# A change to a kernel

A Trainium2 kernel in raw Bass. Each change is traced through the code before it is run; then its result is given, and at the end why.

## The inputs

From the reference program:

~~~python
kernel_name = 'mk_seq_postln_d1_jaxref_r4_720aa2'
~~~

The reference program's inputs, by name, type and shape:

~~~text
L0_attn_x: float32 [8, 512, 256]
L0_attn_Wqkv: float32 [768, 256]
L0_attn_bqkv: float32 [768]
L0_attn_Wout: float32 [256, 256]
L0_attn_bout: float32 [256]
L0_attn_Wimp: float32 [1, 256]
L0_attn_bimp: float32 [1]
L0_attn_Walpha: float32 [16, 256]
L0_attn_balpha: float32 [16]
L0_attn_spike_threshold: float32 []
L0_attn_log_k: float32 [16]
L0_attn_qk_scale: float32 []
L0_ffn_ln1_g: float32 [256]
L0_ffn_ln1_b: float32 [256]
L0_ffn_ln2_g: float32 [256]
L0_ffn_ln2_b: float32 [256]
L0_ffn_Wq: float32 [256, 256]
L0_ffn_Wk: float32 [256, 256]
L0_ffn_Wv: float32 [256, 256]
L0_ffn_Wo: float32 [256, 256]
L0_ffn_Wg: float32 [256, 8]
L0_ffn_W1: float32 [8, 256, 1024]
L0_ffn_b1: float32 [8, 1024]
L0_ffn_W2: float32 [8, 1024, 256]
L0_ffn_b2: float32 [8, 256]
~~~

## The kernel

This version passes the check below. Parts that the changes do not touch are left out, as marked.

~~~python
from contextlib import ExitStack
from math import exp, factorial, log
import concourse.bass as bass
from concourse import mybir
ALU = mybir.AluOpType
ACT = mybir.ActivationFunctionType
AX = mybir.AxisListType
F32 = mybir.dt.float32
F16 = mybir.dt.float16
BF16 = mybir.dt.bfloat16
P = 128
EPS = 1e-5
MASKED = 1e30
LOG_OFFSET = 0.8916015625
LOG_SHIFT = -31.3262757157778
LOG_GAIN = exp(LOG_SHIFT)
ROOT_SHIFT = 5.930873622256664
ROOT_GAIN = -0.0019921336708390485
SQUARE_FLOOR = (log(1.0 + 1e-6 + LOG_OFFSET) + ROOT_SHIFT) ** 2
SINH = [1.0 / factorial(2 * k + 1) for k in range(8)]
def build(nc, a, out):
    x_d = a["L0_attn_x"]
    B, T, C = x_d.shape
    H = a["L0_attn_log_k"].shape[0]
    D = C // H
    E, _, F = a["L0_ffn_W1"].shape
    NT = T // P
    N = B * NT
    CH = C // P
    FC = F // P
    HPC = H // CH
    G = 4
    NG = H // G
    R3 = 3 * D
    QKW = 2 * C
    VAI = C + H + 1
    WCOL = QKW + VAI
    W = [P * (i + 1) for i in range(NT)]
    OFF = {3: 0, 2: 512, 0: 896, 1: 1024}
    SW = sum(W)
    REGIONS = [[3], [2, 0], [1]]
# ... lines 42 to 44 left out
    ROWS = 2 * P
    SLOTS = N + E - 1
    x2_d = nc.dram_tensor("x2_scratch", [B, P, NT, C], F32, kind="Internal").ap()
    BLOCKS = 2 * SLOTS
    SCALE = 128.0
    PER_E = CH * F
    PIECE = F
    WPIECES = 2 * E * PER_E // PIECE
    wp_d = nc.dram_tensor("weight_planes", [4, P, E * PER_E], F16, kind="Internal").ap()
    xm_d = nc.dram_tensor("rows_scratch", [N, P, C], F32, kind="Internal").ap()
    yr_d = nc.dram_tensor("results_scratch", [2 * N + BLOCKS, P, C], F32, kind="Internal").ap()
    with ExitStack() as top:
        def sem(name):
            return top.enter_context(nc.semaphore(name))
        def sb(ctx, name, shape, dt=F32):
            return ctx.enter_context(nc.sbuf_tensor(name, shape, dt))
        X = sb(top, "X", [P, N, C])
# ... lines 62 to 64 left out
        mis = top.enter_context(nc.psum_tensor("misc", [P, 512], F32))
        setup_pool = sem("setup_pool")
        passed = sem("passed")
        with ExitStack() as ctx:
            SUB = 4
            GROUPS = B * NG
            HEADS = B * H
            PERIOD = SUB * H
            STGS = 4
            LOADS = 16 * 2 * 6
            NPT = 5
            NXL = 2
            NYZ = 6
            SHIFT = 64.0
            POS = {0: (0, 0), 1: (512, 0), 3: (896, 384), 2: (1024, 0)}
            WT = sb(ctx, "WT", [P, CH, WCOL])
            WOT = sb(ctx, "WOT", [P, CH, C])
# ... lines 82 to 89 left out
            XI = sb(ctx, "XI", [P, NT, C])
            XR = sb(ctx, "XRa", [P, NT, C])
            xT = sb(ctx, "xT", [P, CH, T])
            QK = sb(ctx, "QK", [P, NT, QKW])
            SQ = sb(ctx, "SQ", [P, NT, 2 * H, D])
            HY = SQ
            QE = XI
            AI = sb(ctx, "AI", [P, 2, NT, H + 1])
# ... lines 98 to 103 left out
            QF = sb(ctx, "QFa", [P, 2, T])
            HI = sb(ctx, "HI", [P, 2, T], F16)
            LO = sb(ctx, "LO", [P, 2, T], F16)
            SST = sb(ctx, "SST", [P, STGS, 2, 2, T], F16)
            SMV = sb(ctx, "SMV", [P, STGS, 2, T], F16)
            VS = sb(ctx, "VSa", [P, 2, NT, H, 32])
            XL = sb(ctx, "XL", [P, NXL, SW])
            YZ = sb(ctx, "YZ", [P, NYZ, SW])
            PT = sb(ctx, "PTa", [P, NPT, SW])
            DG = sb(ctx, "DG", [P, 2, NT, P], F16)
            mn = sb(ctx, "mn", [P, 2, NT])
            yT = sb(ctx, "yTa", [P, T])
            Y = sb(ctx, "Y", [P, 2, NT, C])
            YT = xT
# ... lines 118 to 122 left out
            mP = [ctx.enter_context(nc.psum_tensor(f"mP{i}", [P, 512], F32)) for i in range(2)]
            SeP = [ctx.enter_context(nc.psum_tensor(f"SeP{i}", [P, 512], F32)) for i in range(2)]
            tP = [ctx.enter_context(nc.psum_tensor(f"tPa{i}", [P, 512], F32)) for i in range(2)]
            avP = ctx.enter_context(nc.psum_tensor("avP", [P, 512], F32))
            planes_d = nc.dram_tensor("planes_a_scratch", [2, 2, 4 * CH, P, T], F16, kind="Internal").ap()
            WL = PT[:, :, :].rearrange("p g w -> p (g w)")
            WQR = WL[:, 0:6 * C].rearrange("p (r c) -> p r c", r=6)
            WOR = WL[:, 6 * C:8 * C].rearrange("p (r c) -> p r c", r=2)
            WAR = WL[:, 8 * C:9 * C]
# ... lines 132 to 143 left out
                def _(sp):
                    sp.dma_start(WQR, a["L0_attn_Wqkv"].rearrange("(r p) c -> p r c", p=P)).then_inc(a_w_loaded, 16)
                    sp.dma_start(WOR, a["L0_attn_Wout"].rearrange("(r p) c -> p r c", p=P)).then_inc(a_w_loaded, 16)
                    sp.dma_start(WAR[0:H, :], a["L0_attn_Walpha"]).then_inc(a_w_loaded, 16)
                    sp.dma_start(WAR[H:H + 1, :], a["L0_attn_Wimp"]).then_inc(a_w_loaded, 16)
                    sp.dma_start(XI[:, :, :], x_t[0]).then_inc(x_loaded, 16)
# ... lines 150 to 207 left out
                    def chain(ins):
                        step[0] += 1
                        ins.then_inc(dve_a0, 1)
                        dve.wait_ge(dve_a0, step[0])
# ... lines 212 to 270 left out
            PIECES = [("x", 0, -72), ("x", 1, -69), ("q", 0, -66), ("q", 1, -63), ("q", 2, -60), ("q", 3, -57), ("a", 0, -54),
# ... lines 272 to 274 left out
            UNIT = {"e": 0, "k": CH, "h": 2 * CH}
            BEGIN = -84
            END = PERIOD * (B - 1) + 160
            def at_batch(n, offset):
                d = n - offset
                return d // PERIOD if d % PERIOD == 0 and 0 <= d // PERIOD < B else None
            def at_group(n, offset):
                d = n - offset
                return d // (SUB * G) if d % (SUB * G) == 0 and 0 <= d // (SUB * G) < GROUPS else None
            def at_pair(n, offset):
                d = n - offset
                return d // (2 * SUB) if d % (2 * SUB) == 0 and 0 <= d // (2 * SUB) < HEADS // 2 else None
            def at_norm(n, early, late):
                b = at_batch(n, late)
                if b is not None and b + 3 < B:
                    return b
                b = at_batch(n, early)
                return b if b is not None and b + 3 >= B else None
# ... lines 293 to 302 left out
            def pieces(n, delay, kinds):
                return [(kind, i, at_batch(n - delay, offset)) for kind, i, offset in PIECES
                        if kind in kinds and at_batch(n - delay, offset) is not None]
            with nc.Block() as block:
# ... lines 307 to 460 left out
                    def op(h, o, lo, hi):
                        if o % 2 == 0:
                            return SST[:, (h // 2) % STGS, o // 2, h % 2, lo:hi]
                        return SMV[:, (h // 2) % STGS, o // 2, lo:hi]
                    def value_rows(i, b, r):
                        for k in range(CH):
                            mm = pe.matmul(mis[:, r * C:(r + 1) * C], xT[:, k, (2 * i + r) * P:(2 * i + r + 1) * P],
                                           WT[:, k, QKW:QKW + C], start=(k == 0), stop=(k == CH - 1))
                        return mm
                    def output_rows(i, b, r):
                        for k in range(CH):
                            mm = pe.matmul(mis[:, r * C:(r + 1) * C], YT[:, k, (2 * i + r) * P:(2 * i + r + 1) * P],
                                           WOT[:, k, :], start=(k == 0), stop=(k == CH - 1))
                        return mm
# ... lines 475 to 585 left out
                def _(dve):
                    step = [0]
                    def chain(ins):
                        step[0] += 1
                        ins.then_inc(dve_a, 1)
                        dve.wait_ge(dve_a, step[0])
                    SS, A, MK, G1, R2, Q = (st[:, k, :] for k in (0, 2, 3, 4, 5, 6))
                    al = st[:, 8, 0:NT * (H + 1)].rearrange("p (i h) -> p i h", i=NT)
                    def by_tile(w):
                        return w.rearrange("p (i h) -> p i h", i=NT)
                    for n in range(BEGIN, END):
# ... lines 597 to 686 left out
                        for kind, i, b in pieces(n, 3, "w"):
                            dve.wait_ge(pb_out, nth[kind, i, b] + 1)
                            if i == 0 and b >= 1:
                                dve.wait_ge(rn_ready, b)
# ... lines 691 to 765 left out
        LG = sb(top, "LG", [P, N, E])
        gcol = sb(top, "gcol", [P, 4, CH])
        with ExitStack() as ctx:
            NP = H // 2
            TP = 2 * NT
            PAIRS = B * NP
            GROUPS = B * NG
            TILES = PAIRS * TP
            LAG = 4 * TP
            DEPTH = 64 + R3
            AUG = DEPTH + 2
            RING = 3
            HALF = NP // 2
            HALVES = 2 * B
            LOADS = 16 * 12
            SHIFT = 256.0
            RT = NT // 2
            WQ = sb(ctx, "WQ", [P, CH, 3 * C])
            WO = sb(ctx, "WO", [P, CH, C])
            WG = sb(ctx, "WG", [P, CH, E])
            XN = sb(ctx, "XN", [P, NT, C])
            hT = sb(ctx, "hT", [P, 2, CH, T])
            QF = sb(ctx, "QF", [P, 2 * CH, T])
            HI = sb(ctx, "HIb", [P, 2 * CH, T], F16)
            LO = sb(ctx, "LOb", [P, 2 * CH, T], F16)
            STQ = sb(ctx, "STQ", [P, RING, 2, HALF, T], F16)
            STK = sb(ctx, "STK", [P, RING, HALF, T], F16)
            VS = sb(ctx, "VS", [P, 2, NT * H * (D + 1) + 16])
            VV = VS[:, :, 0:NT * H * (D + 1)].rearrange("p s (r d) -> p s r d", d=D + 1)
            PT = sb(ctx, "PT", [P, 4, 2, NT, T])
            NM = sb(ctx, "NM", [P, 2, 2 * TP])
            NMR = sb(ctx, "NMR", [2 * TP, 2, 2, P], F16)
            nmf = sb(ctx, "nmf", [2 * TP, P])
            yT = sb(ctx, "yT", [P, T])
            Y = sb(ctx, "Yb", [P, 2, NT, C])
            rin = sb(ctx, "rinb", [P, NT, G])
            YT = sb(ctx, "YTb", [P, CH, T])
            X2 = sb(ctx, "X2", [P, NT, C])
            RS = sb(ctx, "RS", [P, NT, C])
            WST = X[:, 0:4, :].rearrange("p n c -> p (n c)")
            WHI = X[:, 4:6, :].rearrange("p n c -> p (n c)").bitcast(F16)
            WLO = X[:, 6:8, :].rearrange("p n c -> p (n c)").bitcast(F16)
# ... lines 808 to 811 left out
            shift_d = nc.dram_tensor("shift_scratch", [2, 2, 2 * TP, P], F16, kind="Internal").ap()
            planes_d = nc.dram_tensor("planes_scratch", [2, 2, 2 * CH, P, T], F16, kind="Internal").ap()
            sP = [ctx.enter_context(nc.psum_tensor(f"sP{i}", [P, 512], F32)) for i in range(2)]
            tP = [ctx.enter_context(nc.psum_tensor(f"tP{i}", [P, 512], F32)) for i in range(3)]
            avP = ctx.enter_context(nc.psum_tensor("avPb", [P, 512], F32))
            bank = [mis, ctx.enter_context(nc.psum_tensor("bankb", [P, 512], F32))]
            b_loaded = sem("b_loaded")
            b_set = sem("b_set")
            stg_set = sem("stg_set")
# ... lines 821 to 829 left out
            bank_full = sem("bank_full")
            bank_out = sem("bank_out")
            bhi = sem("bhi")
            blo = sem("blo")
            pl_stored = sem("pl_stored")
            staged = [sem(f"staged{i}") for i in range(RING)]
            s_full = sem("s_full")
            max_done = sem("max_done")
# ... lines 838 to 855 left out
            dve_b = sem("dve_b")
            def slot(step, t):
                return TP * step + t
            BEGIN = slot(-15, 0)
            END = slot(NP * (B - 1) + 26, 0)
            def at_batch(n, step, t):
                d = n - slot(step, t)
                b = d // (NP * TP)
                return b if d % (NP * TP) == 0 and 0 <= b < B else None
            def at_group(n, step, t):
                d = n - slot(step, t)
                g = d // (2 * TP)
                return g if d % (2 * TP) == 0 and 0 <= g < GROUPS else None
            def at_half(n, step, t):
                d = n - slot(step, t)
                k = d // (HALF * TP)
                return k if d % (HALF * TP) == 0 and 0 <= k < HALVES else None
            def at_piece(n, t):
                d = n - slot(NP + 25, t)
                return d // 9 if d % 9 == 0 and 0 <= d // 9 < WPIECES else None
            def piece_of(k):
                c, half = k // 2, k % 2
                e, at = c % E, (c % E) * PER_E + half * PIECE
                if c < E:
                    return a["L0_ffn_W1"][e].rearrange("(k p) f -> p k f", p=P)[:, half:half + 1, :], 0, at
                rows = FC // 2
                return a["L0_ffn_W2"][e].rearrange("(k p) c -> p k c", p=P)[:, rows * half:rows * (half + 1), :], 2, at
            USES = [("h", 0, -11, 0), ("h", 1, -11, 4), ("q", 0, -8, 1), ("q", 1, -8, 5), ("q", 2, -7, 1), ("q", 3, -7, 5),
                    ("v", 0, -2, 0), ("v", 1, -2, 4), ("y", 0, 18, 2), ("y", 1, 18, 6), ("w", 0, 19, 4), ("w", 1, 20, 0),
                    ("m", 0, 23, 0), ("m", 1, 23, 4), ("l", 0, 24, 7)]
            nth = {}
            for n in range(BEGIN, END):
                for kind, i, step, t in USES:
                    b = at_batch(n, step, t)
# ... lines 890 to 892 left out
            with nc.Block() as block:
                @block.sync
                def _(sp):
# ... lines 896 to 898 left out
                    for n, name in enumerate(["ln1_g", "ln1_b", "ln2_g", "ln2_b"]):
                        sp.dma_start(gcol[:, n, :], a["L0_ffn_" + name].rearrange("(k p) -> p k", p=P),
                                     allow_slow_non_contiguous=True).then_inc(b_loaded, 16)
                    sp.dma_start(WO[:, :, :], a["L0_ffn_Wo"].rearrange("(k p) c -> p k c", p=P)).then_inc(b_loaded, 16)
                    sp.dma_start(WG[:, :, :], a["L0_ffn_Wg"].rearrange("(k p) c -> p k c", p=P)).then_inc(b_loaded, 16)
                    for n in range(BEGIN, END):
                        k = at_piece(n, 0)
                        if k is not None:
                            if k == 0:
                                sp.wait_ge(stored_m, 32)
                                sp.wait_ge(bank_full, nth["m", 1, 1] + 1)
                            else:
                                sp.wait_ge(w_low, k)
# ... lines 912 to 920 left out
                        if g is not None:
# ... lines 922 to 927 left out
                            for par in range(2):
                                sp.dma_start(STQ[DEPTH:AUG, g // 2 % RING, par, p0:p0 + 2, :],
                                             shift_d[g % 2, :, TP * par:TP * par + TP, :].rearrange("r (q i) t -> r q (i t)", q=2)).then_inc(shifted[g % 2], 16)
                        b = at_batch(n, -6, 0)
                        if b is not None:
                            if b >= 2:
                                for k in (2 * b - 4, 2 * b - 3):
                                    sp.wait_ge(staged[k % RING], LOADS * (k // RING + 1))
                            sp.wait_ge(blo, 4 * b + 4)
                            sp.dma_start(planes_d[b % 2, 0].rearrange("u p t -> p u t"), HI[:, :, :]).then_inc(pl_stored, 16)
                            sp.dma_start(planes_d[b % 2, 1].rearrange("u p t -> p u t"), LO[:, :, :]).then_inc(pl_stored, 16)
                        k = at_half(n, -3, 1)
                        if k is not None:
                            b = k // 2
                            if k == 0:
                                sp.wait_ge(stg_set, 4)
                            sp.wait_ge(pl_stored, 32 * b + 32)
                            if k >= RING:
                                sp.wait_ge(t_full, HALF * TP * (k - RING + 1))
                            for par in range(2):
                                for jj, planes in [(0, (0, 0)), (1, (0, 1)), (2, (1, 0))]:
                                    dst = 64 * par + D * jj
                                    q, key = [planes_d[b % 2, planes[qk], CH * qk + k % 2].rearrange("(hh r d) t -> r d hh t", r=2, d=D)[par]
                                              for qk in range(2)]
                                    sp.dma_start(STQ[dst:dst + D, k % RING, par, :, :], q).then_inc(staged[k % RING], 16)
                                    sp.dma_start(STK[dst:dst + D, k % RING, :, :], key).then_inc(staged[k % RING], 16)
                        b = at_batch(n, 21, 6)
                        if b is not None:
# ... lines 956 to 963 left out
                def _(pool):
                    pool.memset(VS[:, :, NT * H * (D + 1):], 0.0).then_inc(b_set, 1)
                    pool.memset(VV[:, :, :, D:D + 1], 1.0).then_inc(b_set, 1)
                    for n in range(BEGIN, END):
                        b = at_batch(n, -13, 0)
                        if b is not None:
                            pool.wait_ge(nr1, b + 1)
                            if b >= 1:
                                pool.wait_ge(bank_full, nth["h", 1, b - 1] + 1)
                            for i in range(NT):
                                pool.tensor_scalar(XN[:, i, :], X[:, NT * b + i, :], rn[:, 0, 0, i:i + 1], rn[:, 0, 1, i:i + 1],
                                                   ALU.mult, ALU.add).then_inc(xn1, 1)
                            if b == 0:
                                pool.memset(STQ[:, :, :, :, :].rearrange("p g r q t -> p (g r q t)").bitcast(F32), 0.0).then_inc(stg_set, 1)
                        for u in range(2 * CH):
                            b = at_batch(n, -8 + u // 2, 4 + 3 * (u % 2))
                            if b is not None:
                                if u == 0 and b >= 1:
                                    pool.wait_ge(pl_stored, 32 * b)
                                pool.wait_ge(bank_out, nth["q", u, b] + 1)
                                pool.tensor_copy(HI[:, u, :], QF[:, u, :]).then_inc(bhi, 1)
                                pool.wait_ge(bhi, 4 * b + u + 1)
                                pool.tensor_tensor(LO[:, u, :], QF[:, u, :], HI[:, u, :], ALU.subtract).then_inc(blo, 1)
                        for half in range(2):
                            b = at_batch(n, 20, 4 * half)
                            if b is not None:
                                rows = slice(RT * half, RT * (half + 1))
                                xr = X[:, NT * b + RT * half:NT * b + RT * (half + 1), :]
                                pool.wait_ge(bank_out, nth["w", half, b] + 1)
                                pool.tensor_tensor(X2[:, rows, :], X2[:, rows, :], xr, ALU.add).then_inc(x2_ready, 1)
                                pool.wait_ge(x2_ready, 2 * b + half + 1)
# ... lines 995 to 1005 left out
                def _(act):
                    for n in range(BEGIN, END):
                        k = at_piece(n, 5)
                        if k is not None:
                            act.wait_ge(wst_loaded, 16 * (k + 1))
                            if k >= 1:
                                act.wait_ge(w_stored, 32 * k)
                            act.activation(WHI, WST, ACT.Copy, scale=SCALE).then_inc(w_high, 1)
                        x = n - LAG
                        if 0 <= x < TILES:
# ... lines 1016 to 1018 left out
                            act.wait_ge(t_full, x + 1)
                            act.activation(PT[:, p % 4, par, kt, :], tP[x % 3][:, :], ACT.Exp).then_inc(exp_done, 1)
                        g = at_group(n, 8, 0)
                        if g is not None:
                            act.wait_ge(av_full, g + 1)
                            if g >= 1:
                                act.wait_ge(yr_full, g)
                            act.activation(yT[:, :], avP[:, :], ACT.Copy).then_inc(yt_out, 1)
                        b = at_batch(n, -14, 1)
                        if b is not None:
                            act.wait_ge(var1, b + 1)
                            act.activation(sd[:, 0, :], mv[:, 0, :, 1], ACT.Sqrt, bias=epsc[:, :]).then_inc(sd1, 1)
# ... lines 1031 to 1034 left out
                        for kind, i, step, t in USES:
# ... lines 1036 to 1038 left out
                            u = nth[kind, i, b]
                            act.wait_ge(bank_full, u + 1)
                            src = bank[u % 2]
                            if kind == "h":
                                if u == 0:
                                    act.wait_ge(b_loaded, 144)
                                act.activation(hT[:, b % 2, i, :], src[:, :], ACT.Identity, scale=gcol[:, 0, i:i + 1],
                                               bias=gcol[:, 1, i:i + 1]).then_inc(bank_out, 1)
                            elif kind == "q":
                                if b >= 1:
                                    act.wait_ge(blo, 4 * (b - 1) + i + 1)
                                act.activation(QF[:, i, :], src[:, :], ACT.Copy,
                                               scale=float(D) ** -0.5 if i < CH else 1.0).then_inc(bank_out, 1)
                            elif kind == "v":
                                if b >= 2:
                                    act.wait_ge(av_full, NG * (b - 1))
                                act.activation(VV[:, b % 2, RT * H * i:RT * H * (i + 1), 0:D],
                                               src[:, :].rearrange("p (r d) -> p r d", d=D), ACT.Copy).then_inc(bank_out, 1)
                            elif kind == "y":
                                act.activation(YT[:, i, :], src[:, :], ACT.Copy).then_inc(bank_out, 1)
                            elif kind == "w":
                                if b >= 1:
                                    act.wait_ge(xn2, NT * b)
                                act.activation(X2[:, RT * i:RT * (i + 1), :].rearrange("p i c -> p (i c)"), src[:, :],
                                               ACT.Copy).then_inc(bank_out, 1)
                            elif kind == "m":
                                act.activation(YT[:, i, :], src[:, :], ACT.Identity, scale=gcol[:, 2, i:i + 1],
                                               bias=gcol[:, 3, i:i + 1]).then_inc(bank_out, 1)
                            else:
                                act.activation(LG[:, NT * b:NT * (b + 1), :].rearrange("p a e -> p (a e)"), src[:, 0:NT * E],
                                               ACT.Copy).then_inc(bank_out, 1)
                @block.tensor
                def _(pe):
                    pe.wait_ge(b_set, 2)
                    def turned(dst, rows, k):
                        for i in range(NT):
                            mm = pe.transpose(dst[:, i * P:(i + 1) * P], rows(i)[:, k * P:(k + 1) * P], ident[:, :])
                        return mm
                    for n in range(BEGIN, END):
                        if 0 <= n < TILES:
                            p, i, par = n // TP, n % TP // 2, n % 2
                            k, q = p // HALF, p % HALF
                            if n % (HALF * TP) == 0:
                                pe.wait_ge(staged[k % RING], LOADS * (k // RING + 1))
                            if n >= 2:
                                pe.wait_ge(max_done, n - 1)
                            pe.matmul(sP[n % 2][:, :], STQ[0:DEPTH, k % RING, par, q, i * P:(i + 1) * P],
                                      STK[0:DEPTH, k % RING, q, :], start=True, stop=True).then_inc(s_full, 1)
                        x = n - LAG
                        if 0 <= x < TILES:
# ... lines 1089 to 1095 left out
                            pe.matmul(tP[x % 3][:, :], STK[0:AUG, k % RING, q, kt * P:(kt + 1) * P],
                                      STQ[0:AUG, k % RING, par, q, :], start=True, stop=True).then_inc(t_full, 1)
                        g = at_group(n, 2, 6)
                        if g is not None:
# ... lines 1100 to 1105 left out
                        for kt in range(NT):
# ... lines 1107 to 1110 left out
                            if kt == 0:
# ... lines 1112 to 1114 left out
                                if g % NG == 0:
                                    pe.wait_ge(bank_out, nth["v", 1, b] + 1)
                                pe.wait_ge(exp_done, 2 * TP * (g + 1))
                            for j in range(G):
# ... lines 1119 to 1127 left out
                                mm = pe.transpose(avP[:, i * P:(i + 1) * P], yT[:, i * P:(i + 1) * P], ident[:, :])
                            mm.then_inc(yr_full, 1)
                        for kind, i, step, t in USES:
                            b = at_batch(n, step, t)
                            if b is None:
                                continue
                            u = nth[kind, i, b]
                            if u >= 2:
                                pe.wait_ge(bank_out, u - 1)
                            dst = bank[u % 2]
                            if kind == "h":
                                pe.wait_ge(xn1, NT * (b + 1))
                                mm = turned(dst, lambda r: XN[:, r, :], i)
                            elif kind == "q":
                                pe.wait_ge(bank_out, nth["h", 1, b] + 1)
                                if b == 0 and i == 0:
                                    pe.wait_ge(b_loaded, 144)
                                for k in range(CH):
                                    mm = pe.matmul(dst[:, :], WQ[:, k, i * P:(i + 1) * P], hT[:, b % 2, k, :],
                                                   start=(k == 0), stop=(k == CH - 1))
                            elif kind == "v":
# ... lines 1149 to 1155 left out
                            elif kind == "w":
                                pe.wait_ge(bank_out, nth["y", 1, b] + 1)
                                for r in range(RT):
                                    for k in range(CH):
# ... lines 1160 to 1164 left out
                            else:
                                pe.wait_ge(bank_out, nth["m", 1, b] + 1)
                                for r in range(NT):
                                    for k in range(CH):
                                        mm = pe.matmul(dst[:, r * E:(r + 1) * E], YT[:, k, r * P:(r + 1) * P], WG[:, k, :],
                                                       start=(k == 0), stop=(k == CH - 1))
                            mm.then_inc(bank_full, 1)
                @block.vector
                def _(dve):
                    steps = [0]
                    def chain(ins):
                        steps[0] += 1
                        ins.then_inc(dve_b, 1)
                        dve.wait_ge(dve_b, steps[0])
                    def stats(which, row, i):
                        chain(dve.bn_stats(bst[:, which, i, :], row))
                        return dve.bn_aggr(mv[:, which, i, :], bst[:, which, i, :])
                    def scales(which):
                        chain(dve.reciprocal(rn[:, which, 0, :], sd[:, which, :]))
                        return dve.scalar_tensor_tensor(rn[:, which, 1, :], mv[:, which, :, 0], -1.0, rn[:, which, 0, :],
                                                        ALU.mult, ALU.mult)
                    for n in range(BEGIN, END):
                        if n == slot(-14, 4):
                            dve.memset(STK[0:64, :, :, :].rearrange("p g q t -> p (g q t)").bitcast(F32), 0.0).then_inc(stg_set, 1)
                            dve.memset(STK[64:96, :, :, :].rearrange("p g q t -> p (g q t)").bitcast(F32), 0.0).then_inc(stg_set, 1)
                            dve.memset(STK[96:128, :, :, :], SHIFT).then_inc(stg_set, 1)
                        k = at_piece(n, 7)
                        if k is not None:
                            dve.wait_ge(w_high, k + 1)
                            dve.scalar_tensor_tensor(WLO, WST, SCALE, WHI, ALU.mult, ALU.subtract).then_inc(w_low, 1)
                        if 0 <= n < TILES:
                            p, i, par = n // TP, n % TP // 2, n % 2
# ... lines 1197 to 1201 left out
                            dve.tensor_reduce(NM[:, g % 2, col:col + 1], sP[n % 2][:, :], AX.X, ALU.max,
                                              negate=True).then_inc(max_done, 1)
                        g = at_group(n, 2, 7)
                        if g is not None:
# ... lines 1206 to 1209 left out
                            chain(dve.tensor_copy(NMR[:, g % 2, 0, :], nmf[:, :]))
                            dve.tensor_tensor(NMR[:, g % 2, 1, :], nmf[:, :], NMR[:, g % 2, 0, :], ALU.subtract).then_inc(nmr_done, 1)
                        g = at_group(n, 8, 4)
                        if g is not None:
                            dve.wait_ge(yr_full, g + 1)
                            b, at = g // NG, G * (g % NG) * D
                            if g % NG == 0 and b >= 2:
                                dve.wait_ge(bank_full, nth["y", 1, b - 2] + 1)
                            av = avP[:, :].rearrange("p (i j d) -> p i j d", i=NT, j=G)
                            chain(dve.reciprocal(rin[:, :, :], av[:, :, :, D]))
# ... lines 1220 to 1246 left out
        with ExitStack() as ctx:
            WHOLE = 12582912.0
            COLS = 2 * N
            KEYS = N // 2
            counts = [KEYS, SLOTS, P, BLOCKS, 1, COLS, BLOCKS, E]
            NUMS = sum(counts)
# ... lines 1253 to 1259 left out
            with ExitStack() as early:
                HS = sb(early, "HS", [P, 2, F])
                HT = sb(early, "HT", [P, 2, F])
                rowhot = sb(early, "rowhot", [P, COLS, P], BF16)
            H32 = sb(ctx, "H32", [P, 4, 2, ROWS])
            HH = sb(ctx, "HH", [P, 2, FC, ROWS], F16)
            HL = sb(ctx, "HL", [P, 2, FC, ROWS], F16)
            XS = sb(ctx, "XS", [P, 2, 2, C])
            YS = sb(ctx, "YS", [P, 2, 2, C])
            XT = sb(ctx, "XT", [P, CH, ROWS])
# ... lines 1270 to 1276 left out
            src = sb(ctx, "src", [P, BLOCKS], mybir.dt.uint32)
            dst = sb(ctx, "dst", [P, BLOCKS], mybir.dt.uint32)
# ... lines 1279 to 1283 left out
            XH = sb(ctx, "XH", [P, 2, CH, ROWS], F16)
            XLO = sb(ctx, "XLO", [P, 2, CH, ROWS], F16)
# ... lines 1286 to 1293 left out
            hP = [ctx.enter_context(nc.psum_tensor(f"hP{i}", [P, 512], F32)) for i in range(4)]
            yP = [ctx.enter_context(nc.psum_tensor(f"yP{i}", [P, 512], F32)) for i in range(2)]
# ... lines 1296 to 1345 left out
            LOOPS = (SLOTS - 3) // 2
# ... lines 1347 to 1384 left out
                    def gather(j):
                        s = j % 2
                        if j >= 2:
                            pool.wait_ge(xt_full, j + 1)
                        for h in range(2):
                            pool.indirect_dma_start(out=XS[:, s, h, :], out_offset=None, in_=xm_d.rearrange("s p c -> (s p) c"),
                                                    in_offset=bass.IndirectOffsetOnAxis(ap=src[:, 2 * j + h:2 * j + h + 1], axis=0)).then_inc(xs_loaded[s], 16)
                    def scatter(j):
                        s = j % 2
                        pool.wait_ge(ys_ready, j + 3)
                        for h in range(2):
                            pool.indirect_dma_start(out=yr_d.rearrange("s p c -> (s p) c"),
                                                    out_offset=bass.IndirectOffsetOnAxis(ap=dst[:, 2 * j + h:2 * j + h + 1], axis=0),
                                                    in_=YS[:, s, h, :], in_offset=None).then_inc(ys_stored[s], 16)
# ... lines 1399 to 1416 left out
                    def turned(s, full, free):
                        act.wait_ge(xt_full, full)
                        act.wait_ge(xh_ready, free)
                        for k in range(CH):
                            ins = act.activation(XT[:, k, :], mis[:, k * ROWS:(k + 1) * ROWS], ACT.Identity,
                                                 scale=gcol[:, 2, k:k + 1], bias=gcol[:, 3, k:k + 1])
                        ins.then_inc(xt_out, 1)
                    def gelu(e, full, free):
                        for f in range(FC):
                            b = f // 2
                            if f % 2 == 0:
                                act.wait_ge(h_full, full + b)
                                act.wait_ge(hl_ready, free + b)
                            ins = act.activation(H32[:, b, f % 2, :], hP[b][:, (f % 2) * ROWS:(f % 2 + 1) * ROWS], ACT.Gelu_apprx_tanh,
                                                 bias=B1T[:, bass.ds(e * FC + f, 1)], scale=1.0 / SCALE)
                            if f % 2 == 1:
                                ins.then_inc(h_out, 1)
                    def expert_of(j):
                        return act.value_load(expert[0:1, bass.ds(j, 1)], min_val=0, max_val=E - 1)
# ... lines 1436 to 1448 left out
                    def normal(b):
                        act.wait_ge(scale_ready, b + 1)
                        for i in range(NT):
                            z = X[:, NT * b + i, :]
                            act.activation(z, z, ACT.Identity, scale=sd[:, b % 2, 1, i:i + 1], bias=sd[:, b % 2, 2, i:i + 1]).then_inc(o_ready, 1)
# ... lines 1454 to 1482 left out
                    def turn(s, loads, free):
                        pe.wait_ge(xs_loaded[s], loads)
                        pe.wait_ge(xh_ready, free)
                        for k in range(CH):
                            for h in range(2):
                                mm = pe.transpose(mis[:, k * ROWS + h * P:k * ROWS + (h + 1) * P], XS[:, s, h, k * P:(k + 1) * P], ident[:, :])
                        mm.then_inc(xt_full, 1)
# ... lines 1490 to 1518 left out
                    def expert_of(j):
                        return pe.value_load(expert[0:1, bass.ds(j, 1)], min_val=0, max_val=E - 1)
# ... lines 1521 to 1539 left out
                    def chain(ins):
                        step[0] += 1
                        ins.then_inc(dve_c, 1)
                        dve.wait_ge(dve_c, step[0])
# ... lines 1544 to 1549 left out
                    def over_e(v):
                        return v.unsqueeze(2).broadcast_to([P, N, E])
# ... lines 1552 to 1557 left out
                    def prefix(src, bufs, n, at):
                        d, turn = 1, 0
                        while d < n:
                            dst = bufs[turn]
                            chain(dve.tensor_copy(at(dst, 0, d), at(src, 0, d)))
                            chain(dve.tensor_tensor(at(dst, d, n), at(src, d, n), at(src, 0, n - d), ALU.add))
                            src, turn, d = dst, 1 - turn, 2 * d
                        return src
# ... lines 1566 to 1601 left out
                    def hot(out, numbers, width, at0, half):
                        return dve.tensor_tensor(out, numbers.unsqueeze(1).broadcast_to([P, N, width]),
                                                 pos[:, at0, half].unsqueeze(2).broadcast_to([P, N, width]), ALU.is_equal)
# ... lines 1605 to 1645 left out
                    def split_x(s, out, done, order):
                        dve.wait_ge(xt_out, out)
                        dve.wait_ge(h_full, done)
                        dve.tensor_copy(XH[:, s, :, :], XT[:, :, :]).then_inc(mid, 1)
                        dve.wait_ge(mid, order)
                        dve.tensor_tensor(XLO[:, s, :, :], XT[:, :, :], XH[:, s, :, :], ALU.subtract).then_inc(xh_ready, 1)
                    def split_h(s, out, done, order):
                        dve.wait_ge(y_full, done)
                        for b in range(4):
                            dve.wait_ge(h_out, out + b)
                            dve.tensor_copy(HH[:, s, 2 * b:2 * b + 2, :], H32[:, b, :, :]).then_inc(mid, 1)
                            dve.wait_ge(mid, order + b)
                            dve.tensor_tensor(HL[:, s, 2 * b:2 * b + 2, :], H32[:, b, :, :], HH[:, s, 2 * b:2 * b + 2, :],
                                              ALU.subtract).then_inc(hl_ready, 1)
                    def result(s, full, stored):
                        dve.wait_ge(y_full, full)
                        if stored is not None:
                            dve.wait_ge(ys_stored[s], stored)
                        dve.tensor_scalar(YS[:, s, :, :].rearrange("p h c -> p (h c)"), yP[s][:, :], 1.0 / SCALE, None, ALU.mult).then_inc(ys_ready, 1)
# ... lines 1665 to 1667 left out
                    def pair(q, first):
                        for s in range(2):
                            split_h(1 - s, 8 * q + (4 * s + 5), 2 * q + (s + 2), 10 * q + (5 * s + 8))
                            split_x(s, 2 * q + (s + 3), 8 * q + (4 * s + 12), 10 * q + (5 * s + 12))
                            result(s, 2 * q + (s + 3), None if first else 32 * q)
# ... lines 1673 to 1682 left out
                    def invert(b):
                        dve.wait_ge(sd3, b + 1)
                        dve.reciprocal(sd[:, b % 2, 1, :], sd[:, b % 2, 0, :]).then_inc(inv_done, 1)
                    def offset(b):
                        dve.wait_ge(inv_done, b + 1)
                        dve.scalar_tensor_tensor(sd[:, b % 2, 2, :], mv[:, b % 2, :, 0], -1.0, sd[:, b % 2, 1, :],
                                                 ALU.mult, ALU.mult).then_inc(scale_ready, 1)
# ... lines 1690 to 1712 left out
def kernel(**inputs):
# ... lines 1714 to 1718 left out
    for name, value in inputs.items():
# ... lines 1720 to 1723 left out
        args[name] = nc.dram_tensor(f"in_{name}", v.shape, mybir.dt.from_np(v.dtype), kind="ExternalInput").ap()
    shape = inputs["L0_attn_x"].shape
    out = nc.dram_tensor("out_x", shape, F32, kind="ExternalOutput").ap()
# ... lines 1727 to 1729 left out
~~~

## The check

Each version is built for the chip and then run in the instruction-level simulator with its race detector on. The run must end, and the outputs must be finite and agree with the reference within bounds. A version can fail by a data race, a semaphore race, a deadlock, NaN or inf, wrong values, a read of memory that it has not written, or a refusal by the build. The simulator fills memory that was never written with NaN and refuses most reads of bytes that still belong to an earlier tile.

## Change 1, to the kernel above

~~~diff
--- before.py
+++ after.py
@@ -1,3 +1,4 @@
+import struct
 from contextlib import ExitStack
 from math import exp, factorial, log
 import concourse.bass as bass
@@ -779,6 +780,7 @@
             HALVES = 2 * B
             LOADS = 16 * 12
             SHIFT = 256.0
+            SHIFT_PAIR = struct.unpack("<f", struct.pack("<ee", SHIFT, SHIFT))[0]
             RT = NT // 2
             WQ = sb(ctx, "WQ", [P, CH, 3 * C])
             WO = sb(ctx, "WO", [P, CH, C])
@@ -831,6 +833,7 @@
             bank_out = sem("bank_out")
             bhi = sem("bhi")
             blo = sem("blo")
+            pl_first = sem("pl_first")
             pl_stored = sem("pl_stored")
             staged = [sem(f"staged{i}") for i in range(RING)]
             s_full = sem("s_full")
@@ -880,9 +883,17 @@
                     return a["L0_ffn_W1"][e].rearrange("(k p) f -> p k f", p=P)[:, half:half + 1, :], 0, at
                 rows = FC // 2
                 return a["L0_ffn_W2"][e].rearrange("(k p) c -> p k c", p=P)[:, rows * half:rows * (half + 1), :], 2, at
-            USES = [("h", 0, -11, 0), ("h", 1, -11, 4), ("q", 0, -8, 1), ("q", 1, -8, 5), ("q", 2, -7, 1), ("q", 3, -7, 5),
+            def staging(k, par):
+                views = []
+                for jj, planes in [(0, (0, 0)), (1, (0, 1)), (2, (1, 0))]:
+                    q, key = [planes_d[k // 2 % 2, planes[qk], CH * qk + k % 2].rearrange("(hh r d) t -> r d hh t", r=2, d=D)[par]
+                              for qk in range(2)]
+                    views.append((64 * par + D * jj, q, key))
+                return views
+            USES = [("h", 0, -11, 0), ("h", 1, -11, 4), ("q", 0, -8, 1), ("q", 2, -8, 5), ("q", 1, -7, 1), ("q", 3, -7, 5),
                     ("v", 0, -2, 0), ("v", 1, -2, 4), ("y", 0, 18, 2), ("y", 1, 18, 6), ("w", 0, 19, 4), ("w", 1, 20, 0),
                     ("m", 0, 23, 0), ("m", 1, 23, 4), ("l", 0, 24, 7)]
+            QORDER = [0, 2, 1, 3]
             nth = {}
             for n in range(BEGIN, END):
                 for kind, i, step, t in USES:
@@ -928,8 +939,16 @@
                             for par in range(2):
                                 sp.dma_start(STQ[DEPTH:AUG, g // 2 % RING, par, p0:p0 + 2, :],
                                              shift_d[g % 2, :, TP * par:TP * par + TP, :].rearrange("r (q i) t -> r q (i t)", q=2)).then_inc(shifted[g % 2], 16)
+                        if n == slot(-7, 0):
+                            sp.wait_ge(blo, 2)
+                            sp.dma_start(planes_d[0, 0, 0:2 * CH:2].rearrange("u p t -> p u t"), HI[:, 0:2 * CH:2, :]).then_inc(pl_first, 16)
+                            sp.dma_start(planes_d[0, 1, 0:2 * CH:2].rearrange("u p t -> p u t"), LO[:, 0:2 * CH:2, :]).then_inc(pl_first, 16)
+                        if n == slot(-6, 0):
+                            sp.wait_ge(blo, 4)
+                            sp.dma_start(planes_d[0, 0, 1:2 * CH:2].rearrange("u p t -> p u t"), HI[:, 1:2 * CH:2, :]).then_inc(pl_stored, 16)
+                            sp.dma_start(planes_d[0, 1, 1:2 * CH:2].rearrange("u p t -> p u t"), LO[:, 1:2 * CH:2, :]).then_inc(pl_stored, 16)
                         b = at_batch(n, -6, 0)
-                        if b is not None:
+                        if b is not None and b >= 1:
                             if b >= 2:
                                 for k in (2 * b - 4, 2 * b - 3):
                                     sp.wait_ge(staged[k % RING], LOADS * (k // RING + 1))
@@ -941,14 +960,13 @@
                             b = k // 2
                             if k == 0:
                                 sp.wait_ge(stg_set, 4)
-                            sp.wait_ge(pl_stored, 32 * b + 32)
+                                sp.wait_ge(pl_first, 32)
+                            else:
+                                sp.wait_ge(pl_stored, 32 * b + 32)
                             if k >= RING:
                                 sp.wait_ge(t_full, HALF * TP * (k - RING + 1))
-                            for par in range(2):
-                                for jj, planes in [(0, (0, 0)), (1, (0, 1)), (2, (1, 0))]:
-                                    dst = 64 * par + D * jj
-                                    q, key = [planes_d[b % 2, planes[qk], CH * qk + k % 2].rearrange("(hh r d) t -> r d hh t", r=2, d=D)[par]
-                                              for qk in range(2)]
+                            for par in range(2 if k > 0 else 1):
+                                for dst, q, key in staging(k, par):
                                     sp.dma_start(STQ[dst:dst + D, k % RING, par, :, :], q).then_inc(staged[k % RING], 16)
                                     sp.dma_start(STK[dst:dst + D, k % RING, :, :], key).then_inc(staged[k % RING], 16)
                         b = at_batch(n, 21, 6)
@@ -975,14 +993,16 @@
                                                    ALU.mult, ALU.add).then_inc(xn1, 1)
                             if b == 0:
                                 pool.memset(STQ[:, :, :, :, :].rearrange("p g r q t -> p (g r q t)").bitcast(F32), 0.0).then_inc(stg_set, 1)
-                        for u in range(2 * CH):
-                            b = at_batch(n, -8 + u // 2, 4 + 3 * (u % 2))
-                            if b is not None:
-                                if u == 0 and b >= 1:
+                        for j, u in enumerate(QORDER):
+                            b = at_batch(n, -8 + j // 2, 4 + 3 * (j % 2))
+                            if b is not None and b >= 1:
+                                if j == 0:
+                                    if b == 1:
+                                        pool.wait_ge(pl_first, 32)
                                     pool.wait_ge(pl_stored, 32 * b)
                                 pool.wait_ge(bank_out, nth["q", u, b] + 1)
                                 pool.tensor_copy(HI[:, u, :], QF[:, u, :]).then_inc(bhi, 1)
-                                pool.wait_ge(bhi, 4 * b + u + 1)
+                                pool.wait_ge(bhi, 4 * b + j + 1)
                                 pool.tensor_tensor(LO[:, u, :], QF[:, u, :], HI[:, u, :], ALU.subtract).then_inc(blo, 1)
                         for half in range(2):
                             b = at_batch(n, 20, 4 * half)
@@ -1024,6 +1044,12 @@
                             if g >= 1:
                                 act.wait_ge(yr_full, g)
                             act.activation(yT[:, :], avP[:, :], ACT.Copy).then_inc(yt_out, 1)
+                        if n == slot(-3, 1):
+                            act.wait_ge(stg_set, 4)
+                            act.wait_ge(pl_first, 32)
+                            for dst, q, key in staging(0, 1):
+                                act.dma_start(STQ[dst:dst + D, 0, 1, :, :], q).then_inc(staged[0], 16)
+                                act.dma_start(STK[dst:dst + D, 0, :, :], key).then_inc(staged[0], 16)
                         b = at_batch(n, -14, 1)
                         if b is not None:
                             act.wait_ge(var1, b + 1)
@@ -1042,11 +1068,16 @@
                             if kind == "h":
                                 if u == 0:
                                     act.wait_ge(b_loaded, 144)
+                                if b == 1 and i == 0:
+                                    act.wait_ge(bank_out, nth["q", 3, 0] + 1)
                                 act.activation(hT[:, b % 2, i, :], src[:, :], ACT.Identity, scale=gcol[:, 0, i:i + 1],
                                                bias=gcol[:, 1, i:i + 1]).then_inc(bank_out, 1)
                             elif kind == "q":
-                                if b >= 1:
-                                    act.wait_ge(blo, 4 * (b - 1) + i + 1)
+                                if b == 0:
+                                    act.activation(HI[:, i, :], src[:, :], ACT.Copy,
+                                                   scale=float(D) ** -0.5 if i < CH else 1.0).then_inc(bhi, 1)
+                                    continue
+                                act.wait_ge(blo, 4 * (b - 1) + QORDER.index(i) + 1)
                                 act.activation(QF[:, i, :], src[:, :], ACT.Copy,
                                                scale=float(D) ** -0.5 if i < CH else 1.0).then_inc(bank_out, 1)
                             elif kind == "v":
@@ -1128,6 +1159,9 @@
                                 mm = pe.transpose(avP[:, i * P:(i + 1) * P], yT[:, i * P:(i + 1) * P], ident[:, :])
                             mm.then_inc(yr_full, 1)
                         for kind, i, step, t in USES:
+                            if kind == "q" and at_batch(n - 2, step, t) == 1:
+                                pe.matmul(bank[nth["q", i, 1] % 2][:, :], WQ[:, 1, i * P:(i + 1) * P], hT[:, 1, 1, :],
+                                          start=False, stop=True).then_inc(bank_full, 1)
                             b = at_batch(n, step, t)
                             if b is None:
                                 continue
@@ -1142,6 +1176,9 @@
                                 pe.wait_ge(bank_out, nth["h", 1, b] + 1)
                                 if b == 0 and i == 0:
                                     pe.wait_ge(b_loaded, 144)
+                                if b == 1:
+                                    pe.matmul(dst[:, :], WQ[:, 0, i * P:(i + 1) * P], hT[:, b % 2, 0, :], start=True, stop=False)
+                                    continue
                                 for k in range(CH):
                                     mm = pe.matmul(dst[:, :], WQ[:, k, i * P:(i + 1) * P], hT[:, b % 2, k, :],
                                                    start=(k == 0), stop=(k == CH - 1))
@@ -1187,7 +1224,14 @@
                         if n == slot(-14, 4):
                             dve.memset(STK[0:64, :, :, :].rearrange("p g q t -> p (g q t)").bitcast(F32), 0.0).then_inc(stg_set, 1)
                             dve.memset(STK[64:96, :, :, :].rearrange("p g q t -> p (g q t)").bitcast(F32), 0.0).then_inc(stg_set, 1)
-                            dve.memset(STK[96:128, :, :, :], SHIFT).then_inc(stg_set, 1)
+                            dve.memset(STK[96:128, :, :, :].rearrange("p g q t -> p (g q t)").bitcast(F32), SHIFT_PAIR).then_inc(stg_set, 1)
+                        for j, u in enumerate(QORDER):
+                            if n == slot(-8 + j // 2, 3 + 4 * (j % 2)):
+                                dve.wait_ge(bhi, j + 1)
+                                dve.scalar_tensor_tensor(LO[:, u, :], bank[nth["q", u, 0] % 2][:, :], float(D) ** -0.5 if u < CH else 1.0,
+                                                         HI[:, u, :], ALU.mult, ALU.subtract).then_inc(blo, 1)
+                                dve.wait_ge(blo, j + 1)
+                                dve.engine_nop().then_inc(bank_out, 1)
                         k = at_piece(n, 7)
                         if k is not None:
                             dve.wait_ge(w_high, k + 1)
~~~

### Trace

1. Hunks in order.
 - `SHIFT_PAIR`: two fp16 256.0 values packed as one fp32, for the `STK[96:128]` memset.
 - New semaphore `pl_first`.
 - `staging(k, par)` replaces the inline views. `USES` swaps q1 and q2. `QORDER = [0, 2, 1, 3]`.
 - SP: batch 0 plane stores are split into even units (`pl_first`) and odd units (`pl_stored`). k=0 staging on SP covers only par 0.
 - Pool: skips batch 0's HI/LO, and uses QORDER and waits on `pl_first` for b=1.
 - ACT: issues six staging DMAs for par 1 of k=0. Batch 0 q writes HI straight from the bank. A new `bank_out` wait comes before h of b=1.
 - PE: batch 1 q is split into two matmuls two slots apart.
 - DVE: fp32 memset, and LO for batch 0 with `engine_nop` incrementing `bank_out`.

2. Sizes. `mis` holds two C-wide rows in 512 columns, so C=256 and CH=2. T=512 gives NT=4 and TP=8. With AUG = 64+3D+2 at most 128 and LOADS=16*12, D=16 and H=16 fit, so NP=8, HALF=4 and one batch is 64 slots. DEPTH is 112 and AUG is 114.

3. Bank order. For b=0 the uses fall at h -88, -84; q0 -63, q2 -59, q1 -55, q3 -51; v -16, -12; h of b=1 at -24, -20. So u is h 0,1; q 2,3,4,5; h(b=1) 6,7; v 8,9. For b=1, q is at n = 1, 5, 9, 13, giving u 10 to 13. Next is h of b=2 at 40.

4. Does another use enter the split group's bank? q0 starts at n=1 and ends at n=3, where `at_batch(n - 2, step, t) == 1`. q2 starts at 5 and ends at 7, and so on to 13 and 15. No use of another batch lies in 1 to 15, since y starts at 146 and l at 199. The score matmuls at n=2 and 3 go to `sP`. The first_mm of another bank clears only its own bank, as the Trainium skill's PSUM page states, so `start=False` adds onto the k=0 product. CH=2, so k=0 and k=1 are all of it.

5. Are counts kept? The first part does `continue` and skips `mm.then_inc(bank_full, 1)`; the deferred matmul increments once. Increments come in order u=10, 11, 12, 13. PE completes matmuls in program order, so the increment covers both writes. `bank_out >= u-1` is awaited before the starting matmul. hT slot 1 is next overwritten by h of b=3, after ACT has waited for `bank_full` past q3 of b=1.

6. Could the delay deadlock? At n=2 and 3 PE waits `max_done` 1 and 2, from DVE, which needs `s_full`. ACT's exps start at n=32. DVE has no printed wait on q of b=1 before then. Group work starts at n=22. No cycle appears.

7. Batch 0 q, j=0. PE fills bank 0 (u=2). ACT waits `bank_full` 3, writes `HI[:,0,:]`, `bhi` becomes 1. DVE waits `bhi` 1 and reads the same bank and HI, so ACT's bank read is finished. DVE writes LO, `blo` 1, waits `blo` 1, and the nop raises `bank_out` to 3. q1 (u=4) waits `bank_out` 3 before overwriting bank 0. j=1 uses bank 1 and u=2; j=3 brings `bank_out` to 6. There is no bank overlap between ACT, DVE and PE.

8. Can `bank_out` be met by the wrong engine's increment? ACT's counts 1 and 2 precede PE's q0, which waits for 2. DVE then gives 3 to 6. ACT's next increment, h0 of b=1, follows `act.wait_ge(bank_out, nth["q", 3, 0] + 1)`, which is 6. Later ACT increments follow in queue order. That mixing is closed by this wait.

9. `bhi` and `blo` change owner too. Pool's first increment is for b=1, after `bank_out` 11, which lies behind all four ACT and DVE increments. Pool waits `bhi` 4+j+1 = 5 to 8. ACT's q of b=1 waits `blo` 1 to 4, already met, and QF has no earlier reader. For b=2 it waits 5 to 8, which are pool's LO steps in QORDER: the right reader for each QF unit.

10. Operands. DVE's `scalar_tensor_tensor` has one PSUM input, one SBUF fp16 input and fp16 SBUF output; scale is 0.25 or 1.0, matching ACT's. LO is psum*scale - HI, the former value up to exact scaling. No two-SBUF-input question arises. The skill's vector page names an `ENGINE_NOP` that reaches the engine; the wait on `blo` before it makes its increment follow the read.

11. Plane stores. SP at -56 waits `blo` 2: units 0 and 2 are done (j=0, 1). `0:2 * CH:2` selects exactly 0 and 2. At -48, `blo` 4 covers 1 and 3. DVE's steps are at -61, -57, -53, -49. k=0 staging reads units `CH*qk + 0` = 0 and 2 after `pl_first` 32. k=1 reads 1 and 3 after `pl_stored` 32. For k=2 and 3 the wait is 64, and b=1 adds 32 to 32. Agreement holds for b=2 (96).

12. HI/LO reuse in b=1: pool waits `pl_first` 32 and `pl_stored` 32 before `HI[:,0,:]`. All four stores have read their bytes. SP's b=1 stores wait `blo` 8, hence cannot feed the count of 32.

13. Staging on two queues. SP gives 6 DMAs (96) at partitions 0 to 47; ACT gives 6 (96) at 64 to 111, par 1. Destinations are disjoint, and 192 = LOADS needs all twelve. k=3 reuses `staged[0]` only after `t_full` 32, which PE reaches after 192. ACT waits `stg_set` 4, three DVE memsets and one pool memset, issued near -108 and -104. `planes_d[0]` is rewritten for b=2 after `staged[0]` 192.

14. Does ACT at -23 stall others into a cycle? `pl_first` needs `blo` 2, from work at -57 and earlier. ACT has issued its HI writes long before. Its names `dst, q, key` are reassigned loop locals that printed code does not reuse afterwards.

15. `SHIFT_PAIR` is 0x5C005C00, a finite fp32 about 1.4e17, stored exactly; each half is fp16 256. The region `STK[96:128]` is contiguous per partition and T is even. DMAs then overwrite 96 to 111 and leave 112, 113 as the shift rows.

16. Hidden lines: ACT's slot offset in USES and the v matmuls' waits are left out; printed accesses do not depend on a guess. One semaphore is added, and no memory.

17. Weighing. The riskiest access is DVE's PSUM read of the bank beside ACT and PE, closed by `dve.wait_ge(bhi, j + 1)` and the nop's `bank_out`. Next is the split accumulation, closed by the empty span between n and n+2. What remains is the builder's view of the nop and the shared DMA semaphore. The forecast is that the version passes.

Verdict before the run: it passes the check (chance of passing: 83 in 100).

### Result

The version passed the check. It also gave the right result on a Trainium2 chip.

## Why change 1 passed

A near version failed with a semaphore race:

~~~text
SemaphoreRace: SP (I-14917) increments semaphore 167:pl_stored from 32 to 48 and is not ordered after Activation (I-15863)'s wait for it >= 32, which can be met by SP (I-14914) (incremented it to 16), SP (I-14915) (incremented it to 32) and also by SP (I-14915) (incremented it to 32) and this update: on hardware the wait may pass after either.
~~~

From that version to this one:

~~~diff
--- before.py
+++ after.py
@@ -834,4 +834,5 @@
             bhi = sem("bhi")
             blo = sem("blo")
+            pl_first = sem("pl_first")
             pl_stored = sem("pl_stored")
             staged = [sem(f"staged{i}") for i in range(RING)]
@@ -941,6 +942,6 @@
                         if n == slot(-7, 0):
                             sp.wait_ge(blo, 2)
-                            sp.dma_start(planes_d[0, 0, 0:2 * CH:2].rearrange("u p t -> p u t"), HI[:, 0:2 * CH:2, :]).then_inc(pl_stored, 16)
-                            sp.dma_start(planes_d[0, 1, 0:2 * CH:2].rearrange("u p t -> p u t"), LO[:, 0:2 * CH:2, :]).then_inc(pl_stored, 16)
+                            sp.dma_start(planes_d[0, 0, 0:2 * CH:2].rearrange("u p t -> p u t"), HI[:, 0:2 * CH:2, :]).then_inc(pl_first, 16)
+                            sp.dma_start(planes_d[0, 1, 0:2 * CH:2].rearrange("u p t -> p u t"), LO[:, 0:2 * CH:2, :]).then_inc(pl_first, 16)
                         if n == slot(-6, 0):
                             sp.wait_ge(blo, 4)
@@ -960,7 +961,7 @@
                             if k == 0:
                                 sp.wait_ge(stg_set, 4)
-                                sp.wait_ge(pl_stored, 32)
+                                sp.wait_ge(pl_first, 32)
                             else:
-                                sp.wait_ge(pl_stored, 32 * b + 64)
+                                sp.wait_ge(pl_stored, 32 * b + 32)
                             if k >= RING:
                                 sp.wait_ge(t_full, HALF * TP * (k - RING + 1))
@@ -997,5 +998,7 @@
                             if b is not None and b >= 1:
                                 if j == 0:
-                                    pool.wait_ge(pl_stored, 32 * b + 32)
+                                    if b == 1:
+                                        pool.wait_ge(pl_first, 32)
+                                    pool.wait_ge(pl_stored, 32 * b)
                                 pool.wait_ge(bank_out, nth["q", u, b] + 1)
                                 pool.tensor_copy(HI[:, u, :], QF[:, u, :]).then_inc(bhi, 1)
@@ -1044,5 +1047,5 @@
                         if n == slot(-3, 1):
                             act.wait_ge(stg_set, 4)
-                            act.wait_ge(pl_stored, 32)
+                            act.wait_ge(pl_first, 32)
                             for dst, q, key in staging(0, 1):
                                 act.dma_start(STQ[dst:dst + D, 0, 1, :, :], q).then_inc(staged[0], 16)
~~~

The easiest place to break is the early staging of k = 0. ACT starts its six loads once the even planes (units 0 and 2) are stored, while SP may already have issued the odd-plane stores. In the near version all four stores increment `pl_stored`, and ACT waits `pl_stored` >= 32. The message names that wait (I-15863), the increments to 16 and 32 (I-14914, I-14915), and the unordered one from 32 to 48 (I-14917). From the differing lines, I-14917 is likely the first store after `sp.wait_ge(blo, 4)`.

The rule is in both the message and the Trainium skill's DMA page. A DMA's 16 is a sum over engines that finish independently, so a later DMA's early increments can fill the count before an earlier one has landed. ACT could then load planes not yet in DRAM.

Here the even stores do `.then_inc(pl_first, 16)` and ACT does `act.wait_ge(pl_first, 32)`. Only those two stores increment `pl_first`, so 32 needs both in full. The odd stores alone bring `pl_stored` to its first 32. The batch 1 stores wait for `blo` 8, which needs Pool's batch 1 work, behind `pool.wait_ge(pl_first, 32)` and `pool.wait_ge(pl_stored, 32 * b)`. They cannot feed that 32.

The trace in hindsight. The forecast was right. Steps 11 and 12 carry it: they give each pair of stores its own count and show that batch 1's stores cannot supply the 32. They never ask what ACT's wait would accept if the four stores shared one semaphore, and step 17 ranks the PSUM read first, so the near version's danger is closed without being named. Step 7 slips in one number: it gives `j=1` as u=2, while in the use count of step 3 that q2 is u=3, which is what puts it in bank 1 (2 is only its unit in `QORDER`). The passed check and the right chip result settle step 17's doubts about `engine_nop` and the shared `staged[0]` for this program. Step 16 leaves ACT's hidden slot offset and the v waits open; the printed lines alone do not close them.

To carry over. When a DMA batch is split so that a consumer on another queue can start after the first part, check whether the later part's DMAs can increment the semaphore it waits on while ordered neither after that wait nor after the increments that the wait counts. If they can, the threshold does not show that the first part has landed.
